# Attention schedule rework: a ten-slot probabilities ring, later PV and layer-norm transposes in layer 0, and a new merge order for slot heads and follow-up work

A Trainium2 kernel in raw Bass, reviewed for correctness before it was run.

## The reference

~~~python
import numpy as np
import jax
import jax.numpy as jnp
def _softmax(x, axis=-1):
    return jax.nn.softmax(x, axis=axis)
def _gelu(x):
    return jax.nn.gelu(x, approximate=True)
def _silu(x):
    return jax.nn.silu(x)
def _sigmoid(x):
    return jax.nn.sigmoid(x)
def _layernorm(x, axis=-1, eps=1e-05):
    m = jnp.mean(x, axis=axis, keepdims=True)
    v = jnp.var(x, axis=axis, keepdims=True)
    return (x - m) / jnp.sqrt(v + eps)
def _scatter_add(tgt, idx, src, axis=0):
    return tgt.at[idx].add(src)
def _segment_sum(src, seg, n):
    return jax.ops.segment_sum(src, seg, n)
kernel_name = 'mk_prb_d2_jaxref_r8_69645a'
def setup_inputs(seed: int=0):
    np.random.seed(seed)
    _w = jnp.asarray
    def _L0_attn_setup():
        import jax, jax.numpy as jnp
        import numpy as np
        EMBED = 512
        NUM_Q_HEADS = 32
        NUM_KV_HEADS = 8
        HEAD_DIM = EMBED // NUM_Q_HEADS
        N_REP = 4
        key = jax.random.key(seed)
        k_x, k_q, k_k, k_v, k_o = jax.random.split(key, 5)
        B, T = (2, 256)
        kv_dim = HEAD_DIM * NUM_KV_HEADS
        s = 1.0 / np.sqrt(EMBED)
        return {'x': jax.random.normal(k_x, (B, T, EMBED), dtype=jnp.float32), 'Wq': jax.random.normal(k_q, (EMBED, EMBED), dtype=jnp.float32) * s, 'Wk': jax.random.normal(k_k, (kv_dim, EMBED), dtype=jnp.float32) * s, 'Wv': jax.random.normal(k_v, (kv_dim, EMBED), dtype=jnp.float32) * s, 'Wo': jax.random.normal(k_o, (EMBED, EMBED), dtype=jnp.float32) * s}
    _L0_attn_in = _L0_attn_setup()
    def _L0_ffn_setup():
        import jax, jax.numpy as jnp
        import numpy as np
        HIDDEN_SIZE = 512
        D_FF = 4 * HIDDEN_SIZE
        BATCH, SEQ = (2, 256)
        key = jax.random.key(seed)
        k0, k1, k2, k3, k4 = jax.random.split(key, 5)
        scale = 0.02
        return {'hidden_states': jax.random.normal(k0, (BATCH, SEQ, HIDDEN_SIZE), dtype=jnp.float32), 'W1': jax.random.normal(k1, (HIDDEN_SIZE, D_FF), dtype=jnp.float32) * scale, 'fc1_bias': jax.random.normal(k2, (D_FF,), dtype=jnp.float32) * scale, 'W2': jax.random.normal(k3, (D_FF, HIDDEN_SIZE), dtype=jnp.float32) * scale, 'fc2_bias': jax.random.normal(k4, (HIDDEN_SIZE,), dtype=jnp.float32) * scale}
    _L0_ffn_in = _L0_ffn_setup()
    def _L1_attn_setup():
        import jax, jax.numpy as jnp
        import numpy as np
        HIDDEN = 512
        N_HEADS = 32
        N_KV = 8
        HEAD_DIM = HIDDEN // N_HEADS
        Q_PER_KV = N_HEADS // N_KV
        SEQ = 256
        ROPE_BASE = 1000000.0
        POS_SCALE = 1.0
        SM_SCALE = 1.0 / HEAD_DIM
        BLOCK = 64
        LOCAL_BLOCKS = 16
        VERT_STRIDE = 8
        def _blocksparse_mask(seq_len):
            nb = seq_len // BLOCK
            qb = np.arange(nb)[:, None]
            kb = np.arange(nb)[None, :]
            bmask = (kb <= qb) & ((qb - kb < LOCAL_BLOCKS) | ((kb + 1) % VERT_STRIDE == 0))
            emask = np.kron(bmask, np.ones((BLOCK, BLOCK), dtype=bool))
            i = np.arange(seq_len)
            emask &= i[:, None] >= i[None, :]
            return jnp.asarray(emask)
        def _rope(x, cos, sin):
            x1, x2 = jnp.split(x, 2, axis=-1)
            rot = jnp.concatenate([-x2, x1], axis=-1)
            return x * cos[None, :, None, :] + rot * sin[None, :, None, :]
        key = jax.random.key(seed)
        k1, k2, k3, k4, k5 = jax.random.split(key, 5)
        qkv_out = (N_HEADS + 2 * N_KV) * HEAD_DIM
        return {'hidden_states': jax.random.normal(k1, (1, SEQ, HIDDEN), dtype=jnp.float32), 'w_qkv': jax.random.normal(k2, (qkv_out, HIDDEN), dtype=jnp.float32) * 0.02, 'b_qkv': jnp.zeros((qkv_out,), dtype=jnp.float32), 'w_dense': jax.random.normal(k3, (HIDDEN, HIDDEN), dtype=jnp.float32) * 0.02, 'b_dense': jnp.zeros((HIDDEN,), dtype=jnp.float32)}
    _L1_attn_in = _L1_attn_setup()
    def _L1_ffn_setup():
        import jax, jax.numpy as jnp
        import numpy as np
        M = 512
        K = 512
        def _make_2to4_mask(key, shape):
            scores = jax.random.normal(key, shape)
            g = scores.reshape(shape[0], shape[1] // 4, 4)
            rank = jnp.argsort(jnp.argsort(-jnp.abs(g), axis=-1), axis=-1)
            return (rank < 2).reshape(shape).astype(jnp.float32)
        key = jax.random.key(seed)
        k_x, k_w12, k_b12, k_w3, k_b3, k_m = jax.random.split(key, 6)
        x = jax.random.normal(k_x, (4, 256, K), dtype=jnp.float32)
        w12_dense = jax.random.normal(k_w12, (2 * M, K), dtype=jnp.float32) * (1.0 / np.sqrt(K))
        mask12 = _make_2to4_mask(k_m, (2 * M, K))
        w12 = w12_dense * mask12
        b12 = jax.random.normal(k_b12, (2 * M,), dtype=jnp.float32) * 0.01
        w3 = jax.random.normal(k_w3, (M, M), dtype=jnp.float32) * (1.0 / np.sqrt(M))
        b3 = jax.random.normal(k_b3, (M,), dtype=jnp.float32) * 0.01
        return {'x': x, 'w12': w12, 'b12': b12, 'w3': w3, 'b3': b3}
    _L1_ffn_in = _L1_ffn_setup()
    _d = {'L0_attn_x': _L0_attn_in['x'], 'L0_attn_Wq': _L0_attn_in['Wq'], 'L0_attn_Wk': _L0_attn_in['Wk'], 'L0_attn_Wv': _L0_attn_in['Wv'], 'L0_attn_Wo': _L0_attn_in['Wo'], 'L0_ffn_W1': _L0_ffn_in['W1'], 'L0_ffn_fc1_bias': _L0_ffn_in['fc1_bias'], 'L0_ffn_W2': _L0_ffn_in['W2'], 'L0_ffn_fc2_bias': _L0_ffn_in['fc2_bias'], 'L1_attn_w_qkv': _L1_attn_in['w_qkv'], 'L1_attn_b_qkv': _L1_attn_in['b_qkv'], 'L1_attn_w_dense': _L1_attn_in['w_dense'], 'L1_attn_b_dense': _L1_attn_in['b_dense'], 'L1_ffn_w12': _L1_ffn_in['w12'], 'L1_ffn_b12': _L1_ffn_in['b12'], 'L1_ffn_w3': _L1_ffn_in['w3'], 'L1_ffn_b3': _L1_ffn_in['b3']}
    _x0 = _d['L0_attn_x']
    _d['L0_attn_x'] = jax.random.normal(jax.random.fold_in(jax.random.key(seed), 1), (4, 256, 512), dtype=_x0.dtype)
    del _x0
    return _d
def reference(L0_attn_x, L0_attn_Wq, L0_attn_Wk, L0_attn_Wv, L0_attn_Wo, L0_ffn_W1, L0_ffn_fc1_bias, L0_ffn_W2, L0_ffn_fc2_bias, L1_attn_w_qkv, L1_attn_b_qkv, L1_attn_w_dense, L1_attn_b_dense, L1_ffn_w12, L1_ffn_b12, L1_ffn_w3, L1_ffn_b3):
    def _L0_attn_ref(x, Wq, Wk, Wv, Wo):
        import jax, jax.numpy as jnp
        import numpy as np
        EMBED = 512
        NUM_Q_HEADS = 32
        NUM_KV_HEADS = 8
        HEAD_DIM = EMBED // NUM_Q_HEADS
        N_REP = 4
        B, T, C = x.shape
        q = (x @ Wq.T).reshape(B, T, NUM_Q_HEADS, HEAD_DIM).transpose(0, 2, 1, 3)
        k = (x @ Wk.T).reshape(B, T, NUM_KV_HEADS, HEAD_DIM).transpose(0, 2, 1, 3)
        v = (x @ Wv.T).reshape(B, T, NUM_KV_HEADS, HEAD_DIM).transpose(0, 2, 1, 3)
        k = jnp.repeat(k, N_REP, axis=1)
        v = jnp.repeat(v, N_REP, axis=1)
        scale = 1.0 / np.sqrt(HEAD_DIM).astype(np.float32)
        attn = jnp.einsum('bhqd,bhkd->bhqk', q, k) * scale
        attn = jax.nn.softmax(attn, axis=-1)
        out = jnp.einsum('bhqk,bhkd->bhqd', attn, v)
        out = out.transpose(0, 2, 1, 3).reshape(B, T, C)
        return out @ Wo.T
    def _L0_ffn_ref(hidden_states, W1, fc1_bias, W2, fc2_bias):
        import jax, jax.numpy as jnp
        import numpy as np
        HIDDEN_SIZE = 512
        D_FF = 4 * HIDDEN_SIZE
        BATCH, SEQ = (2, 256)
        orig_shape = hidden_states.shape
        x = hidden_states.astype(jnp.float32).reshape(-1, HIDDEN_SIZE)
        h = jax.nn.gelu(x @ W1 + fc1_bias)
        out = (h @ W2).reshape(orig_shape).astype(hidden_states.dtype)
        return out + fc2_bias
    def _L1_attn_ref(hidden_states, w_qkv, b_qkv, w_dense, b_dense):
        import jax, jax.numpy as jnp
        import numpy as np
        HIDDEN = 512
        N_HEADS = 32
        N_KV = 8
        HEAD_DIM = HIDDEN // N_HEADS
        Q_PER_KV = N_HEADS // N_KV
        SEQ = 256
        ROPE_BASE = 1000000.0
        POS_SCALE = 1.0
        SM_SCALE = 1.0 / HEAD_DIM
        BLOCK = 64
        LOCAL_BLOCKS = 16
        VERT_STRIDE = 8
        def _blocksparse_mask(seq_len):
            nb = seq_len // BLOCK
            qb = np.arange(nb)[:, None]
            kb = np.arange(nb)[None, :]
            bmask = (kb <= qb) & ((qb - kb < LOCAL_BLOCKS) | ((kb + 1) % VERT_STRIDE == 0))
            emask = np.kron(bmask, np.ones((BLOCK, BLOCK), dtype=bool))
            i = np.arange(seq_len)
            emask &= i[:, None] >= i[None, :]
            return jnp.asarray(emask)
        def _rope(x, cos, sin):
            x1, x2 = jnp.split(x, 2, axis=-1)
            rot = jnp.concatenate([-x2, x1], axis=-1)
            return x * cos[None, :, None, :] + rot * sin[None, :, None, :]
        B, S, _ = hidden_states.shape
        qkv = jnp.einsum('bsh,oh->bso', hidden_states, w_qkv) + b_qkv
        qkv = qkv.reshape(B, S, N_KV, Q_PER_KV + 2, HEAD_DIM)
        q = qkv[:, :, :, :Q_PER_KV].reshape(B, S, N_HEADS, HEAD_DIM)
        k = qkv[:, :, :, Q_PER_KV]
        v = qkv[:, :, :, Q_PER_KV + 1]
        inv_freq = 1.0 / ROPE_BASE ** (jnp.arange(0, HEAD_DIM, 2, dtype=jnp.float32) / HEAD_DIM)
        t = jnp.arange(S, dtype=jnp.float32) * POS_SCALE
        freqs = jnp.outer(t, inv_freq)
        emb = jnp.concatenate([freqs, freqs], axis=-1)
        cos, sin = (jnp.cos(emb), jnp.sin(emb))
        q = _rope(q, cos, sin)
        k = _rope(k, cos, sin)
        k = jnp.repeat(k, Q_PER_KV, axis=2)
        v = jnp.repeat(v, Q_PER_KV, axis=2)
        mask = _blocksparse_mask(S)
        scores = jnp.einsum('bqhd,bkhd->bhqk', q, k) * SM_SCALE
        scores = jnp.where(mask[None, None], scores, jnp.finfo(scores.dtype).min)
        probs = jax.nn.softmax(scores, axis=-1)
        ctx = jnp.einsum('bhqk,bkhd->bqhd', probs, v).reshape(B, S, HIDDEN)
        out = jnp.einsum('bsh,oh->bso', ctx, w_dense) + b_dense
        return out
    def _L1_ffn_ref(x, w12, b12, w3, b3):
        import jax, jax.numpy as jnp
        import numpy as np
        M = 512
        K = 512
        def _make_2to4_mask(key, shape):
            scores = jax.random.normal(key, shape)
            g = scores.reshape(shape[0], shape[1] // 4, 4)
            rank = jnp.argsort(jnp.argsort(-jnp.abs(g), axis=-1), axis=-1)
            return (rank < 2).reshape(shape).astype(jnp.float32)
        x12 = jnp.einsum('bsk,mk->bsm', x, w12) + b12
        x1, x2 = jnp.split(x12, 2, axis=-1)
        x4 = jax.nn.silu(x1) * x2
        return jnp.einsum('bsm,nm->bsn', x4, w3) + b3
    x = L0_attn_x
    xn = _layernorm(x, axis=-1)
    x = x + _L0_attn_ref(xn, L0_attn_Wq, L0_attn_Wk, L0_attn_Wv, L0_attn_Wo) + _L0_ffn_ref(xn, L0_ffn_W1, L0_ffn_fc1_bias, L0_ffn_W2, L0_ffn_fc2_bias)
    xn = _layernorm(x, axis=-1)
    x = x + _L1_attn_ref(xn, L1_attn_w_qkv, L1_attn_b_qkv, L1_attn_w_dense, L1_attn_b_dense) + _L1_ffn_ref(xn, L1_ffn_w12, L1_ffn_b12, L1_ffn_w3, L1_ffn_b3)
    return x
_drawn_inputs = setup_inputs
def setup_inputs(seed=0):
    import zlib
    import numpy as np
    out = dict(_drawn_inputs(seed))
    spreads = {'L1_attn_b_qkv': (0.0, 0.1), 'L1_attn_b_dense': (0.0, 0.1)}
    factors = {'L0_ffn_fc1_bias': 5.357, 'L0_ffn_fc2_bias': 2.883, 'L1_ffn_b12': 8.0, 'L1_ffn_b3': 6.458}
    for name, (base, spread) in spreads.items():
        noise = np.random.default_rng([zlib.crc32(name.encode()), seed]).standard_normal(out[name].shape)
        drawn = base * np.exp(spread * noise) if base else spread * noise
        out[name] = jnp.asarray(drawn.astype(out[name].dtype))
    for name, factor in factors.items():
        out[name] = (out[name] * factor).astype(out[name].dtype)
    return out
~~~

## The kernel before

This version passed the check below.

Parts that the change does not touch are left out, as marked.

~~~python
from contextlib import ExitStack
import numpy as np
import concourse.bass as bass
from concourse import mybir
F32 = mybir.dt.float32
F32R = mybir.dt.float32r
BF16 = mybir.dt.bfloat16
I32 = mybir.dt.int32
ALU = mybir.AluOpType
ACT = mybir.ActivationFunctionType
AX = mybir.AxisListType
P = 128
B, T, D = 4, 256, 512
HD = 16
NH, NKV = 32, 8
REP = NH // NKV
KT = D // P
QKV = (NH + 2 * NKV) * HD
S = 4
UH = NH // S
TT = T // P
NT = B * TT
LU = B * S
UNITS = 2 * LU
ROWS = 96
MROW = 96
EPS = 1e-5
SCALES = (1.0 / 4.0, 1.0 / 16.0)
MASKED = -1e38
GUESS = 0x5F3759DF
CHUNKS = (2048 // P, 512 // P)
PIECE = 512
RAW = 4
MT_SLOT = 5
RING = 3
ST_BANKS = (0, 1)
WORK_BANKS = (2, 3, 4, 5, 7)
PV_BANK = 6
HID = 4
HT = 4
COST = {"up": 681, "down": 681, "wo": 693, "qkv": 363, "xn": 440, "v": 220, "st": 233, "m": 235, "mt": 110, "pv": 995}
def halves(x):
    return {"up": 4, "down": 2, "wo": 4, "qkv": 8}.get(x[0], 1)
def parts(x):
    return [("part", x, p) for p in range(halves(x) - 1)] + [x]
def slot_of(n):
    return n % RING
def half_tiles(L, h):
    ns = sorted((B * L + 2 * h, B * L + 2 * h + 1), key=slot_of)
    return [TT * (n % B) + t for n in ns for t in range(TT)]
def cost(x):
    return COST.get((x[1] if x[0] == "part" else x)[0], 0)
def spread(slots, fill, weights):
    total = sum(map(cost, fill)) + sum(cost(x) for slot in slots for x in slot)
    done, k, upto = 0.0, 0, 0.0
    for slot, w in zip(slots, weights):
        upto += total * w / sum(weights)
        done += sum(map(cost, slot))
        while k < len(fill) and (cost(fill[k]) == 0 or done + cost(fill[k]) / 2 <= upto):
            slot.append(fill[k])
            done += cost(fill[k])
            k += 1
    slots[-1] += fill[k:]
    return slots
def followers(x):
    if x[0] == "xn":
        return [(1, ("drain", x))]
    if x[0] == "qkv" and direct(x):
        return [(1, ("drain", x)), (1, ("store",) + x[1:])]
    if x[0] == "qkv":
        return [(1, ("drain", x)), (2, ("turn", x)), (4, ("round", x)), (4, ("store",) + x[1:])]
    if x[0] == "up" and x[1] == 0 and x[2] % 2 == 1:
        c = x[2]
        if c == 1:
            return [(0, ("hidden", 0, 0)), (0, ("hidden", 0, 1)), (10, ("hidden_lo", 0, 0)), (11, ("hidden_lo", 0, 1))]
        return [(0, ("hidden", 0, c - 1)), (0, ("hidden", 0, c)), (1, ("hidden_lo", 0, c - 1)), (2, ("hidden_lo", 0, c))]
    if x[0] == "up" and x[1] == 1:
        c = x[2]
        if x[3] == 0:
            return [(0, ("gate", c))]
        return [(0, ("hidden", 1, c)), (2, ("hidden_hi", 1, c)), (3, ("hidden_lo", 1, c))]
    if x[0] == "down":
        return [(1, ("add",) + x[1:])]
    if x[0] == "split":
        return [(1, ("low", x))]
    return []
def with_followers(slots):
    due = [[] for _ in range(len(slots) + 5)]
    o = []
    for g, slot in enumerate(slots):
        head = [k for k, x in enumerate(slot) if x[0] in ("st", "m", "mt", "mrow")]
        cut = head[-1] + 1 if head else 0
        for x in slot[:cut] + due[g] + slot[cut:]:
            o.append(x)
            for d, y in followers(x):
                if d == 0:
                    o.append(y)
                else:
                    due[g + d].append(y)
    for left in due[len(slots):]:
        o += left
    return o
def split(L, what, *ks):
    return [("split", L, what, k) for k in ks]
def start_slots():
    o = [[("stats", 0, 0), ("root", 0, 0), ("rstd", 0, 0), ("ln", 0)] + split(0, "attn", 4, 5)]
    o += [[("xn", 0, 0), ("xn", 0, 1)] + split(0, "attn", 0, 1)]
    o += [[("stats", 0, 1), ("root", 0, 1), ("rstd", 0, 1), ("ln", 1)]]
    o += [parts(("qkv", 0, 2)) + split(0, "attn", 2, 3)]
    o += [parts(("qkv", 0, 0))]
    o += [[("xn", 1, 0), ("xn", 1, 1)] + split(0, "up", 0, 1)]
    o += [parts(("qkv", 0, 1)) + [("v", 0)]]
    o += [parts(("up", 0, 0, 0)) + [("load_q", 2), ("fill", 0)], parts(("up", 0, 1, 0))]
    ms = spread([[("m", 0, i)] for i in range(8)], parts(("qkv", 1, 2)), [1] * 8)
    later = parts(("qkv", 1, 0))
    ms += spread([[("m", 1, i)] for i in range(4)], later, [1] * 4)
    ms[1].append(("fill", 1))
    ms[4].append(("fill", 2))
    ms[7].append(("mrow", 0))
    ms[8] += [("mt", 0), ("load_bias",)]
    ms[9] += split(0, "up", 2, 3)
    ms[10] += split(0, "down", 0, 1)
    return o + ms
def unit_slots(u):
    L, v = divmod(u, LU)
    n, s = divmod(u, S)
    b = n - B * L
    slots = [[("st", u, i)] for i in range(8)]
    for i in range(8):
        if i < 4 and u + 1 < UNITS:
            slots[i].append(("m", u + 1, i + 4))
        if i >= 4 and u + 2 < UNITS:
            slots[i].append(("m", u + 2, i - 4))
        if i == MT_SLOT and u + 1 < UNITS:
            slots[i] += [("mt", u + 1), ("mrow", u + 1)]
    if s == 2 and n + 1 < 2 * B:
        slots[0].append(("load_k", n + 1, 0))
    if s == 0 and n > 0:
        slots[0].append(("load_k", n, 1))
    if 0 < u < UNITS - 2:
        slots[0].append(("load_q", u + 2))
    if u > 0:
        slots[1].append(("pv", u - 1, 1))
        slots[2].append(("norm", u - 1, 0))
        slots[3] += [("norm", u - 1, 1), ("norm", u - 1, 2)]
        slots[4].append(("norm", u - 1, 3))
        slots[5].append(("ctx", u - 1))
    slots[5].append(("pv", u, 0))
    if s == 0 and n > 0:
        slots[2].append(("v", n))
    fill = []
    if u < LU - 1:
        p = u + 1
        fill += parts(("up", 0, 2 * p, 0)) + parts(("up", 0, 2 * p + 1, 0))
    else:
        c, j = divmod(u - (LU - 1), 2)
        if c < 2 * CHUNKS[1]:
            fill += parts(("up", 1, c, j))
    if u == 0:
        slots[5].append(("bias",))
        slots[2].append(("stats", 0, 2, 0))
        slots[3].append(("stats", 0, 2, 1))
        for j in range(3):
            slots[4 + j].append(("newton", 0, 2, j))
    if u == 1:
        slots[2].append(("stats", 0, 3, 0))
        slots[3].append(("stats", 0, 3, 1))
        for j in range(3):
            slots[4 + j].append(("newton", 0, 3, j))
    if s == 0 and B <= n + 2 < 2 * B:
        c = n + 2 - B
        slots[2].append(("stats", 1, c, 0))
        slots[4].append(("stats", 1, c, 1))
        for j in range(3):
            slots[5 + j].append(("newton", 1, c, j))
    if s == 3 and n + 2 < 2 * B:
        for c in ((0, 1, 2) if n == 0 else (n + 2,)):
            slots[2 if n else 2 * c].append(("plus", c // B, TT * (c % B)))
            slots[4 if n else 2 * c + 1].append(("plus", c // B, TT * (c % B) + 1))
    if s == 2 and n + 2 < 2 * B:
        slots[2].append(("ln", n + 2))
        slots[4].append(("xn", n + 2, 0))
        slots[5].append(("xn", n + 2, 1))
    if u < LU:
        fill += [x for t in range(HT) for x in parts(("down", 0, u, t))]
    else:
        q, t = divmod(v - 3, 4)
        if 0 <= q < CHUNKS[1] - 1:
            fill += parts(("down", 1, q, t))
        if u == UNITS - 1:
            for t, i in enumerate((2, 3, 5, 6)):
                slots[i] += parts(("down", 1, q, t))
    if s == 3 and n + 2 < 2 * B:
        k = 4 if u == LU - 1 else len(fill)
        fill[k:k] = parts(("qkv", n + 2, 2))
    if s == 0 and 0 < n < 2 * B - 1:
        fill += parts(("qkv", n + 1, 0))
    if s == 2 and n + 1 < 2 * B:
        fill += parts(("qkv", n + 1, 1))
    if s == 1 and n > 0:
        k = 8 if u < LU else 0
        fill = fill[:k] + parts(("wo", n - 1, 0)) + parts(("wo", n - 1, 1)) + fill[k:]
    if u < LU - 2:
        slots[4] += split(0, "up", 2 * u + 4, 2 * u + 5)
    if 0 < u < LU:
        slots[1] += split(0, "down", 2 * u, 2 * u + 1)
    if u < S:
        slots[7] += split(0, "attn", 6 + u)
    if LU - 6 <= u < LU - 3:
        k = (2, 0, 1)[u - (LU - 6)]
        slots[7] += split(1, "attn", 2 * k, 2 * k + 1)
    if u in (LU + 1, LU + 2):
        k = 6 + 2 * (u - LU - 1)
        slots[3] += split(1, "attn", k)
        slots[7] += split(1, "attn", k + 1)
    if u == LU - 2:
        slots[5] += split(1, "up", 0, 1)
    if u >= LU and v < CHUNKS[1] * 4 - 2:
        slots[5] += split(1, "up", v + 2)
    if u >= LU and v % 4 == 2:
        slots[6] += split(1, "down", 2 * (v // 4), 2 * (v // 4) + 1)
    return spread(slots, fill, WEIGHTS[L])
WEIGHTS = ((1, 1, 1, 1.3, 1.3, 1, 1, 1), (1, 1, 1, 1.3, 1.3, 1, 1, 1))
def end_slots():
    u, n = UNITS - 1, 2 * B - 1
    a, b = parts(("wo", n, 0)), parts(("wo", n, 1))
    return [[("pv", u, 1), ("norm", u, 0), ("norm", u, 1), ("norm", u, 2), ("norm", u, 3), ("ctx", u)] + a[:3] + b[:3], a[3:] + b[3:]]
def program_order():
    slots = start_slots()
# ... lines 230 to 232 left out
    for tile in range(NT):
        k = max(k for k, x in enumerate(o) if adds_to(x) == (1, tile))
        rows = [j for j, x in enumerate(o) if j > k and x[0] == "mrow"]
        o.insert((rows[0] if rows else k) + 1, ("out", tile))
    return o
# ... lines 238 to 266 left out
def emptied_by(step):
    if step[0] in ("m", "mt", "v", "wo") or step[0] == "qkv" and not direct(step):
        return step
    if step[0] == "drain" and (step[1][0] == "xn" or direct(step[1])):
        return step[1]
    if step[0] == "add":
# ... lines 273 to 280 left out
def numbered(order, *kinds):
    return {x: k for k, x in enumerate(x for x in order if x[0] in kinds)}
def build(nc, x_in, attn_w, up_w, down_w, up_b, qkv_b, out_b, rope, out):
    order = program_order()
    wk = numbered(order, "m", "mt", "xn", "qkv", "v", "wo", "down")
    em = {x: k for k, x in enumerate(y for y in map(emptied_by, order) if y and y[0] != "up" and (y[0] != "qkv" or direct(y)))}
    cp = numbered(order, "xn", "qkv")
    sp = numbered(order, "split")
    pls = numbered(order, "plus")
    lows = [x[1] for x in order if x[0] == "low"]
    lo_dve = {x: k for k, x in enumerate(x for x in lows if low_on_dve(x))}
    lo_pool = {x: k for k, x in enumerate(x for x in lows if not low_on_dve(x))}
    stg = numbered(order, "store")
    stt = {("stats",) + x[1:]: k for x, k in numbered(order, "root").items()}
    ups = numbered(order, "up")
    hids = numbered(order, "hidden")
    hips = {x: k for k, x in enumerate(x for x in order if x[0] == "qkv" and x[1] >= B)}
    rounds = {x: k for k, x in enumerate(x[1] for x in order if x[0] == "round")}
    bank_of, before = work_banks(order, wk)
    add_before, latest = {}, {}
# ... lines 301 to 312 left out
    qscr = nc.dram_tensor("q_parts", (2 * B, S, 2 * HD, UH * T), F32, kind="Internal").ap()
    kscr = nc.dram_tensor("k_parts", (2 * B, 4, HD, NKV * T), F32, kind="Internal").ap()
    with ExitStack() as ctx:
        def sb(name, shape, dt=F32):
            return ctx.enter_context(nc.sbuf_tensor(name, shape, dt))
        def sem(name):
            return ctx.enter_context(nc.semaphore(name))
        banks = ctx.enter_context(nc.psum_tensor("banks", [P, 8, 512], F32))
        x_res = sb("x_res", [P, NT, D])
        w_qkv = sb("w_qkv", [P, 2, 3, KT, 2 * P], F32R)
        w_out = sb("w_out", [P, 2, S, D], F32R)
        raw = sb("raw", [P, RAW, PIECE])
        w_up = sb("w_up", [P, 2, 2, PIECE], F32R)
        w_down = sb("w_down", [P, 2, 2, PIECE], F32R)
        hid = sb("hid", [P, HID, 2, 512], F32R)
        hid_f = sb("hid_f", [P, 2, 512])
        xn = sb("xn", [P, TT, D])
        xnT = sb("xnT", [P, RING, 2, KT, T], F32R)
        q_sb = sb("q_sb", [P, RING, UH, T], F32R)
        k_sb = sb("k_sb", [P, NKV, T], F32R)
        v_t = sb("v_t", [P, 2, T])
        v_sb = sb("v_sb", [P, TT, NKV, 2 * HD])
        stage = sb("stage", [P, 2, 2, 2, T], F32R)
        probs = sb("probs", [P, 8, 512])
        neg_max = sb("neg_max", [P, S, UH, TT])
        max_t = sb("max_t", [TT * UH, 2, P], F32R)
        o_tok = sb("o_tok", [P, 2 * T])
        o_rec = sb("o_rec", [P, 16])
        o_div = sb("o_div", [P, T])
        o_t = sb("o_t", [P, T])
        ctxT = sb("ctxT", [P, 2, S, T], F32R)
        qkv_v = sb("qkv_v", [P, 2, T])
        rot_a = sb("rot_a", [P, 2, T])
        rot_b = sb("rot_b", [P, 2, T])
        table = sb("table", [P, 2, T])
        bias_qkv = sb("bias_qkv", [P, QKV // P])
        bias_up = sb("bias_up", [P, 24])
        bias_out = sb("bias_out", [P, 2, D])
        ident = sb("ident", [P, P])
        zero = sb("zero", [P, 1])
        mask_qk = sb("mask_qk", [P, T])
        bn = sb("bn", [P, NT, 6])
        mv = sb("mv", [P, NT, 2])
        var_e = sb("var_e", [P, NT])
        dev = sb("dev", [P, NT])
# ... lines 358 to 388 left out
        mask_done = sem("mask_done")
        pv_done = sem("pv_done")
        o_turned = sem("o_turned")
        o_inverted = sem("o_inverted")
# ... lines 393 to 406 left out
        out_done = sem("out_done")
        def st_index(u, i):
            return 8 * u + i
        def unit(u):
# ... lines 411 to 472 left out
        IDENT, K_ZERO, ONES_V, ALL_MADE, EARLY = 3, 4, 5, 8, 6
        block = ctx.enter_context(nc.Block())
        @block.sync
        def _(sp_):
# ... lines 477 to 485 left out
            for x in order:
# ... lines 487 to 517 left out
                if x[0] == "load_q":
# ... lines 519 to 522 left out
                    if u >= RING:
                        sp_.wait_ge(st_filled, st_index(u - RING, 7) + 1)
                    for e in range(2):
                        sp_.dma_start(q_sb[32 * e:32 * e + 32, u % RING, :, :].rearrange("p g t -> p (g t)").bitcast(F32),
                                      qscr[n, s]).then_inc(q_loaded[u % RING], 16)
                if x[0] == "load_k":
# ... lines 529 to 531 left out
                    if n:
                        sp_.wait_ge(st_filled, st_index(S * (n - 1) + 2 * f + 1, 7) + 1)
                    g = slice(4 * f * T, (4 * f + 4) * T)
                    sp_.dma_start(k_sb[0:4 * HD, 4 * f:4 * f + 4, :].rearrange("p g t -> p (g t)").bitcast(F32),
                                  kscr[n].rearrange("q d x -> (q d) x")[:, g]).then_inc(k_loaded[f], 16)
                if x[0] == "mrow":
                    u = x[1]
                    sp_.wait_ge(wk_emptied, em[("mt", u)] + 1)
                    if u >= RING:
                        sp_.wait_ge(st_filled, st_index(u - RING, 7) + 1)
                    sp_.dma_start(q_sb[MROW:MROW + 1, u % RING, :, :].rearrange("o h t -> o (h t)").bitcast(F32),
                                  max_t[:, u % 2, :].bitcast(F32)).then_inc(m_loaded[u % RING], 16)
# ... lines 544 to 553 left out
        def _(pool):
# ... lines 555 to 586 left out
            def in_order():
                pool.wait_ge(*done[0])
            for x in order:
                if x[0] == "low":
                    x = x[1]
                    k = sp[x]
                    if x in lo_pool:
                        _, to = piece(*x[1:])
                        pool.wait_ge(hi_split, k + 1)
                        in_order()
                        nc.gpsimd.tensor_tensor(to[1], raw[:, k % RAW, :], to[0].bitcast(F32),
                                                ALU.subtract).then_inc(lo_split_pool, 1)
                        done[0] = (lo_split_pool, lo_pool[x] + 1)
                    if k == EARLY + 1:
                        pool.wait_ge(first_q[0], 64)
                        for j in range(RAW):
                            load(EARLY + 2 + j)
                    elif EARLY + 2 <= k and k + RAW < len(pieces) or k in (EARLY - RAW, EARLY - RAW + 1):
                        load(k + RAW)
                if x[0] == "st" and x[1] >= LU:
                    _, u, i = x
                    tri = probs[:, i, 0:512 if i < 4 else 2 * P].rearrange("p (r t) -> p r t", r=2)[:, :, 0:P]
                    pool.wait_ge(exp_done, st_index(u, i) + 1)
                    in_order()
                    nc.gpsimd.affine_select(out=tri, in_=tri, compare_op=ALU.is_ge, fill=0.0, base=0,
                                            pattern=[[0, 2], [1, P]], channel_multiplier=-1).then_inc(mask_done, 1)
                    done[0] = (mask_done, st_index(u - LU, i) + 1)
                if x[0] == "bias":
                    pool.wait_ge(bias_loaded, 48)
                    in_order()
                    nc.gpsimd.tensor_tensor(bias_out[:, 1, :], bias_out[:, 1, :], bias_more, ALU.add).then_inc(bias_summed, 1)
                    done[0] = (bias_summed, 1)
                if x[0] == "plus":
                    _, L, tile = x
                    n, t = B * L + tile // TT, tile % TT
                    pool.wait_ge(ln_done, TT * n + t + 1)
                    if add_before[x]:
                        wait_tile_sum(pool, add_before[x])
                    in_order()
                    nc.gpsimd.tensor_tensor(x_res[:, tile, :], x_res[:, tile, :], bias_out[:, L, :], ALU.add).then_inc(plus_done, 1)
                    done[0] = (plus_done, pls[x] + 1)
                if x[0] == "ctx":
                    u = x[1]
# ... lines 630 to 658 left out
        def _(pe):
# ... lines 660 to 663 left out
            def three(out_ap, lhs, rhs, first, stop, **kw):
                for j, (a, b_) in enumerate(((0, 0), (1, 0), (0, 1))):
                    mm = nc.tensor.matmul(out_ap, lhs(a), rhs(b_), start=first and j == 0, stop=stop and j == 2, **kw)
                return mm
            pe.wait_ge(made, IDENT)
            for step in order:
# ... lines 670 to 673 left out
                def mine(groups):
                    w = len(groups) // count
                    return groups[part * w:part * w + w]
                if x[0] == "xn":
                    _, n, t = x
                    k = work(x)
                    pe.wait_ge(ln_done, TT * n + t + 1)
                    for c in range(KT):
                        mm = nc.tensor.transpose(banks[:, k, c * P:c * P + P], xn[:, t, c * P:c * P + P], ident[:, :])
                    mm.then_inc(wk_filled, 1)
                if x[0] == "qkv":
                    _, n, pair = x
                    k = work(x) if opens else bank_of[x]
                    if opens:
                        pe.wait_ge(wk_emptied, em[("xn", n, 1)] + 1)
                        wait_low_part(pe, ("split", n // B, "attn", 2 * pair + 1))
                    for j, c in mine([(j, c) for j in range(2) for c in range(KT)]):
# ... lines 691 to 695 left out
                if x[0] == "v":
# ... lines 697 to 699 left out
                    for t in range(TT):
                        mm = nc.tensor.transpose(banks[:, k, t * P:t * P + P], v_t[:, n % 2, t * P:t * P + P], ident[:, :])
                    mm.then_inc(wk_filled, 1)
                if x[0] == "m":
# ... lines 704 to 720 left out
                    for r in range(2):
                        mm = nc.tensor.matmul(banks[:, k, r * T:r * T + w],
                                              q_sb[0:ROWS, u % RING, 2 * g + r, t * P:t * P + P], k_sb[0:ROWS, 4 * f + g, 0:w],
                                              start=r == 0, stop=r == 1, skip_group_check=True)
                    mm.then_inc(wk_filled, 1)
                if x[0] == "mt":
                    u = x[1]
                    n, s, f = unit(u)
                    k = work(x)
                    pe.wait_ge(wk_emptied, em[("m", u, 7)] + 1)
                    nc.tensor.transpose(banks[0:TT * UH, k, 0:P], neg_max[:, s, :, :].rearrange("p h t -> p (h t)"),
                                        ident[:, :]).then_inc(wk_filled, 1)
                if x[0] == "st":
                    _, u, i = x
                    n, s, f = unit(u)
                    t, g = divmod(i, 4)
                    k = st_index(u, i)
                    bank_k = ST_BANKS[k % 2]
                    if k >= 2:
                        pe.wait_ge(exp_done, k - 1)
# ... lines 741 to 744 left out
                    keys = k_sb[0:MROW + 1, 4 * f + g, t * P:t * P + P]
                    bank = banks[:, bank_k, :].rearrange("p (r t) -> p r t", r=2)
                    if n < B or t == 0:
                        mm = nc.tensor.matmul(bank, keys, q_sb[0:MROW + 1, u % RING, 2 * g:2 * g + 2, :], start=True, stop=True)
                    else:
                        later = banks[:, bank_k, 0:2 * P].rearrange("p (r t) -> p r t", r=2)
                        mm = nc.tensor.matmul(later, keys, q_sb[0:MROW + 1, u % RING, 2 * g:2 * g + 2, P:], start=True, stop=True)
                    mm.then_inc(st_filled, 1)
                if x[0] == "pv":
                    _, u, t = x
                    n, s, f = unit(u)
                    if n < B:
                        pe.wait_ge(exp_done, st_index(u, 4 * t + 3) + 1)
                    else:
                        pe.wait_ge(mask_done, st_index(u - LU, 4 * t + 3) + 1)
                    if t == 0 and u:
                        pe.wait_ge(o_turned, u)
                    if t == 0 and s == 0:
                        pe.wait_ge(wk_emptied, em[("v", n)] + 1)
                    for g in range(4):
                        o = banks[32 * g:32 * g + 32, PV_BANK, :]
                        p_ = probs[:, 4 * t + g, :]
                        if n >= B and t == 1:
                            o = o.rearrange("p (r t) -> p r t", r=2)[:, :, P:2 * P]
                            p_ = p_[:, 0:2 * P].rearrange("p (r t) -> p r t", r=2)
                        mm = nc.tensor.matmul(o, v_sb[:, t, 4 * f + g, :], p_, start=t == 0, stop=t == 1,
                                              skip_group_check=True)
                    mm.then_inc(pv_done, 1)
                if x[0] == "wo":
                    _, n, t = x
                    k = work(x) if opens else bank_of[x]
                    pe.wait_ge(ctx_lo, S * n + part + 1)
                    if opens:
                        wait_low_part(pe, ("split", n // B, "attn", 9))
                    for s in mine(range(S)):
                        mm = three(banks[:, k, :], lambda h: ctxT[:, h, s, t * P:t * P + P],
                                   lambda h: w_out[:, h, s, :], s == 0, s == S - 1)
                    if closes:
                        mm.then_inc(wk_filled, 1)
                if x[0] == "up":
                    _, L, c, j = x
                    n0, n1 = sorted((B * L + 2 * (c // CHUNKS[L]), B * L + 2 * (c // CHUNKS[L]) + 1), key=slot_of)
                    a, b_ = slot_of(n0), slot_of(n1)
                    slot = (c + j) % 2 if L == 0 else j
                    k = work(x) if opens else bank_of[x]
                    if opens:
                        wait_low_part(pe, ("split", L, "up", c if L == 0 else 2 * c + j))
                        for n in (n0, n1):
                            pe.wait_ge(wk_emptied, em[("xn", n, 1)] + 1)
                    for q in mine(range(KT)):
                        mm = three(banks[:, k, :].rearrange("p (n t) -> p n t", n=2),
                                   lambda e: w_up[:, slot, e, q * P:q * P + P],
                                   lambda e: xnT[:, a:b_ + 1:b_ - a, e, q, :], q == 0, q == KT - 1)
                    if closes:
                        mm.then_inc(up_done, 1)
                if x[0] == "down":
# ... lines 801 to 806 left out
                    for e in mine(range(2)):
                        c = 2 * p + e
                        mm = three(banks[:, k, :], lambda h: hid[:, c % HID, h, t * P:t * P + P],
                                   lambda h: w_down[:, c % 2, h, :], e == 0, e == 1, skip_group_check=True)
                    if closes:
                        mm.then_inc(wk_filled, 1)
        @block.scalar
        def _(act):
            for x in order:
                if x[0] == "split":
                    k = sp[x]
                    _, to = piece(*x[1:])
                    act.wait_ge(raw_loaded[k % RAW], 16 * (k // RAW + 1))
                    wait_weights_free(act, *x[1:])
                    nc.scalar.copy(to[0], raw[:, k % RAW, :]).then_inc(hi_split, 1)
                if x[0] == "fill":
                    act.wait_ge(made, 1)
                    nc.scalar.copy(q_sb[64:ROWS, x[1], :, :].rearrange("p g t -> p (g t)"),
                                   zero[64:ROWS, :].to_broadcast([ROWS - 64, UH * T])).then_inc(q_zeroed, 1)
                if x[0] == "root":
                    k = stt[("stats",) + x[1:]]
                    tiles = stat_tiles(x)
                    t = slice(tiles[0], tiles[-1] + 1)
                    act.wait_ge(var_ready, k + 1)
                    nc.scalar.activation(dev[:, t], var_e[:, t], ACT.Sqrt).then_inc(dev_ready, 1)
                if x[0] == "xn":
                    _, n, t = x
                    act.wait_ge(wk_filled, wk[x] + 1)
                    if n >= RING and t == 0:
                        m = n - RING
                        act.wait_ge(wk_filled, max(wk[("qkv", m, j)] for j in range(3)) + 1)
                        act.wait_ge(up_done, ups[up_last[m // B, m % B // 2]] + 1)
                    nc.scalar.copy(xnT[:, slot_of(n), 0, :, t * P:t * P + P],
                                   banks[:, bank_of[x], :].rearrange("p (k t) -> p k t", k=KT)).then_inc(wk_copied, 1)
                if x[0] == "qkv":
                    _, n, pair = x
                    k = stg[("store", n, pair)]
                    w = 2 if pair < 2 else 1
                    bank = banks[:, bank_of[x], :].rearrange("p (j t) -> p j t", j=2)
                    act.wait_ge(wk_filled, wk[x] + 1)
                    if n < B:
                        wait_stage_free(act, k)
                        ins = nc.scalar.copy(stage[:, k % 2, 0, 0:w, :], bank[:, 0:w, :])
                    else:
                        act.wait_ge(c_loaded, 48)
                        if hips[x]:
                            act.wait_ge(rot_cos, hips[x])
                            act.wait_ge(rot_done, hips[x])
                        for j in range(w):
                            ins = nc.scalar.activation(qkv_v[:, j, :], bank[:, j, :], ACT.Identity,
                                                       bias=bias_qkv[:, 2 * pair + j:2 * pair + j + 1])
                    if pair == 2:
                        if n > 1:
                            act.wait_ge(wk_filled, wk[("v", n - 2)] + 1)
                        if n < B:
                            ins = nc.scalar.copy(v_t[:, n % 2, :], bank[:, 1, :])
                        else:
                            ins = nc.scalar.activation(v_t[:, n % 2, :], bank[:, 1, :], ACT.Identity, bias=bias_qkv[:, 5:6])
                    ins.then_inc(wk_copied, 1)
                if x[0] == "round":
                    x = x[1]
                    _, n, pair = x
                    k = stg[("store", n, pair)]
                    w = 2 if pair < 2 else 1
                    act.wait_ge(rot_done, hips[x] + 1)
                    wait_stage_free(act, k)
                    nc.scalar.copy(stage[:, k % 2, 0, 0:w, :], rot_b[:, 0:w, :]).then_inc(rot_hi, 1)
                if x[0] == "st":
                    _, u, i = x
                    n, s, f = unit(u)
                    t = i // 4
                    k = st_index(u, i)
                    act.wait_ge(st_filled, k + 1)
                    if u:
                        act.wait_ge(pv_done, 2 * (u - 1) + t + 1)
                    w = 2 * P if n >= B and t == 1 else 512
                    nc.scalar.activation(probs[:, i, 0:w], banks[:, ST_BANKS[k % 2], 0:w], ACT.Exp,
                                         scale=SCALES[n // B]).then_inc(exp_done, 1)
                if x[0] == "ctx":
                    u = x[1]
                    n, s, f = unit(u)
                    act.wait_ge(o_back, u + 1)
                    if n and s == 0:
                        act.wait_ge(wk_filled, wk[("wo", n - 1, 1)] + 1)
                    nc.scalar.copy(ctxT[:, 0, s, :], o_t[:, :]).then_inc(ctx_hi, 1)
                if x[0] == "hidden" and x[1] == 0:
                    c = x[2]
                    bank = banks[:, bank_of["up", 0, c, 0], :]
                    act.wait_ge(up_done, ups["up", 0, c, 0] + 1)
                    act.wait_ge(c_loaded, 48)
                    if c >= HID:
                        wait_pair_used(act, (0, (c - HID) // 2))
                    if c >= 2:
                        act.wait_ge(lo_done, c - 1)
                    bias = bias_up[:, c % CHUNKS[0]:c % CHUNKS[0] + 1]
                    nc.scalar.activation(hid[:, c % HID, 0, :], bank, ACT.Gelu_apprx_tanh, bias=bias).then_inc(hi_done, 1)
                    nc.scalar.activation(hid_f[:, c % 2, :], bank, ACT.Gelu_apprx_tanh, bias=bias).then_inc(full_done, 1)
                if x[0] == "gate":
                    c = x[1]
                    k = 2 * CHUNKS[0] + c
                    act.wait_ge(up_done, ups["up", 1, c, 0] + 1)
                    if c:
                        act.wait_ge(full_done, k)
                    else:
                        act.wait_ge(lo_done, k - 1)
                    cc = 16 + c % CHUNKS[1]
                    nc.scalar.activation(hid_f[:, 0, :], banks[:, bank_of["up", 1, c, 0], :], ACT.Silu,
                                         bias=bias_up[:, cc:cc + 1]).then_inc(gate_done, 1)
                if x[0] == "hidden_hi":
                    _, L, c = x
                    k = hids[("hidden", L, c)]
                    act.wait_ge(full_done, k + 1)
                    m_, c_ = chunk_at(k - HID)
                    wait_pair_used(act, (m_, c_ // 2))
                    nc.scalar.copy(hid[:, c % HID, 0, :], hid_f[:, 1, :]).then_inc(hi_done, 1)
        @block.vector
        def _(dve):
# ... lines 924 to 928 left out
            for x in order:
# ... lines 930 to 936 left out
                if x[0] == "stats":
                    L = x[1]
# ... lines 939 to 977 left out
                if x[0] == "ln":
                    n = x[1]
                    for t in range(TT):
                        tile = TT * (n % B) + t
                        if n:
                            dve.wait_ge(wk_filled, wk[("xn", n - 1, t)] + 1)
                        nc.vector.tensor_scalar(xn[:, t, :], x_res[:, tile, :], mv[:, tile, 0:1], rstd[:, tile:tile + 1],
                                                ALU.subtract, ALU.mult).then_inc(ln_done, 1)
# ... lines 986 to 1021 left out
                if x[0] == "v":
# ... lines 1023 to 1026 left out
                    if n:
                        dve.wait_ge(pv_done, 2 * S * n)
                    nc.vector.tensor_copy(v_sb[:, :, :, 0:HD],
                                          banks[:, bank_of[x], 0:TT * P].rearrange("p (t g d) -> p t g d", t=TT, g=NKV)
                                          ).then_inc(wk_emptied, 1)
                if x[0] == "m":
# ... lines 1033 to 1036 left out
                    if n:
                        dve.wait_ge(wk_filled, wk[("mt", u - S)] + 1)
                    w = T if n < B or t == 1 else P
                    if n >= B:
# ... lines 1041 to 1052 left out
                if x[0] == "mt":
# ... lines 1054 to 1057 left out
                    nc.vector.tensor_scalar(max_t[:, u % 2, :], banks[0:TT * UH, bank_of[x], 0:P],
                                            1.0 if u < LU else -1.0, None, ALU.mult).then_inc(wk_emptied, 1)
                if x[0] == "norm":
                    _, u, k = x
                    if k == 0:
                        dve.wait_ge(pv_done, 2 * u + 2)
                        if u:
                            dve.wait_ge(o_divided, u)
                        nc.vector.transpose(o_tok[:, :], banks[:, PV_BANK, :]).then_inc(o_turned, 1)
                    by = o_tok[:, :].rearrange("p (r q c) -> p r q c", r=2, q=8)
                    if k == 1:
# ... lines 1069 to 1111 left out
_PERM_HEAD = [[4 * (4 * (s // 2) + g) + 2 * (s % 2) + r for g in range(4) for r in range(2)] for s in range(S)]
# ... lines 1113 to 1146 left out
def kernel(**inputs):
# ... lines 1148 to 1151 left out
    a = {k: nc.dram_tensor(f"in_{k}", v.shape, F32, kind="ExternalInput").ap() for k, v in arrays.items()}
    out = nc.dram_tensor("out", (B, T, D), F32, kind="ExternalOutput").ap()
# ... lines 1154 to 1158 left out
~~~

## The change

The change lets the exponentials run further ahead of the PV matmuls by turning `probs` from eight fixed slots into a ring of `PROBS = 10`, indexed by the running score number. In layer 0 the first PV half of a unit moves to slot 1 of the next unit, where the second half already stands, which takes PV off the path behind the current unit's scores. The `xn` transposes of layer 0 move one slot later. `load_k` and `load_q` join the leading group of a slot, so these prefetches are issued ahead of follow-up work carried over from earlier slots.

~~~diff
--- before.py
+++ after.py
@@ -30,8 +30,9 @@
 GUESS = 0x5F3759DF
 CHUNKS = (2048 // P, 512 // P)
 PIECE = 512
 RAW = 4
+PROBS = 10
 MT_SLOT = 5
 RING = 3
 ST_BANKS = (0, 1)
 WORK_BANKS = (2, 3, 4, 5, 7)
@@ -87,9 +88,9 @@
 def with_followers(slots):
     due = [[] for _ in range(len(slots) + 5)]
     o = []
     for g, slot in enumerate(slots):
-        head = [k for k, x in enumerate(slot) if x[0] in ("st", "m", "mt", "mrow")]
+        head = [k for k, x in enumerate(slot) if x[0] in ("st", "m", "mt", "mrow", "load_k", "load_q")]
         cut = head[-1] + 1 if head else 0
         for x in slot[:cut] + due[g] + slot[cut:]:
             o.append(x)
             for d, y in followers(x):
@@ -139,14 +140,15 @@
         slots[0].append(("load_k", n, 1))
     if 0 < u < UNITS - 2:
         slots[0].append(("load_q", u + 2))
     if u > 0:
-        slots[1].append(("pv", u - 1, 1))
+        slots[1] += [("pv", u - 1, t) for t in range(0 if u <= LU else 1, 2)]
         slots[2].append(("norm", u - 1, 0))
         slots[3] += [("norm", u - 1, 1), ("norm", u - 1, 2)]
         slots[4].append(("norm", u - 1, 3))
         slots[5].append(("ctx", u - 1))
-    slots[5].append(("pv", u, 0))
+    if u >= LU:
+        slots[5].append(("pv", u, 0))
     if s == 0 and n > 0:
         slots[2].append(("v", n))
     fill = []
     if u < LU - 1:
@@ -178,10 +180,10 @@
             slots[2 if n else 2 * c].append(("plus", c // B, TT * (c % B)))
             slots[4 if n else 2 * c + 1].append(("plus", c // B, TT * (c % B) + 1))
     if s == 2 and n + 2 < 2 * B:
         slots[2].append(("ln", n + 2))
-        slots[4].append(("xn", n + 2, 0))
-        slots[5].append(("xn", n + 2, 1))
+        slots[5 if L == 0 else 4].append(("xn", n + 2, 0))
+        slots[6 if L == 0 else 5].append(("xn", n + 2, 1))
     if u < LU:
         fill += [x for t in range(HT) for x in parts(("down", 0, u, t))]
     else:
         q, t = divmod(v - 3, 4)
@@ -332,9 +334,9 @@
         k_sb = sb("k_sb", [P, NKV, T], F32R)
         v_t = sb("v_t", [P, 2, T])
         v_sb = sb("v_sb", [P, TT, NKV, 2 * HD])
         stage = sb("stage", [P, 2, 2, 2, T], F32R)
-        probs = sb("probs", [P, 8, 512])
+        probs = sb("probs", [P, PROBS, 512])
         neg_max = sb("neg_max", [P, S, UH, TT])
         max_t = sb("max_t", [TT * UH, 2, P], F32R)
         o_tok = sb("o_tok", [P, 2 * T])
         o_rec = sb("o_rec", [P, 16])
@@ -604,9 +606,9 @@
                     elif EARLY + 2 <= k and k + RAW < len(pieces) or k in (EARLY - RAW, EARLY - RAW + 1):
                         load(k + RAW)
                 if x[0] == "st" and x[1] >= LU:
                     _, u, i = x
-                    tri = probs[:, i, 0:512 if i < 4 else 2 * P].rearrange("p (r t) -> p r t", r=2)[:, :, 0:P]
+                    tri = probs[:, st_index(u, i) % PROBS, 0:512 if i < 4 else 2 * P].rearrange("p (r t) -> p r t", r=2)[:, :, 0:P]
                     pool.wait_ge(exp_done, st_index(u, i) + 1)
                     in_order()
                     nc.gpsimd.affine_select(out=tri, in_=tri, compare_op=ALU.is_ge, fill=0.0, base=0,
                                             pattern=[[0, 2], [1, P]], channel_multiplier=-1).then_inc(mask_done, 1)
@@ -762,9 +764,9 @@
                     if t == 0 and s == 0:
                         pe.wait_ge(wk_emptied, em[("v", n)] + 1)
                     for g in range(4):
                         o = banks[32 * g:32 * g + 32, PV_BANK, :]
-                        p_ = probs[:, 4 * t + g, :]
+                        p_ = probs[:, st_index(u, 4 * t + g) % PROBS, :]
                         if n >= B and t == 1:
                             o = o.rearrange("p (r t) -> p r t", r=2)[:, :, P:2 * P]
                             p_ = p_[:, 0:2 * P].rearrange("p (r t) -> p r t", r=2)
                         mm = nc.tensor.matmul(o, v_sb[:, t, 4 * f + g, :], p_, start=t == 0, stop=t == 1,
@@ -876,12 +878,12 @@
                     n, s, f = unit(u)
                     t = i // 4
                     k = st_index(u, i)
                     act.wait_ge(st_filled, k + 1)
-                    if u:
-                        act.wait_ge(pv_done, 2 * (u - 1) + t + 1)
+                    if k >= PROBS:
+                        act.wait_ge(pv_done, (k - PROBS) // 4 + 1)
                     w = 2 * P if n >= B and t == 1 else 512
-                    nc.scalar.activation(probs[:, i, 0:w], banks[:, ST_BANKS[k % 2], 0:w], ACT.Exp,
+                    nc.scalar.activation(probs[:, k % PROBS, 0:w], banks[:, ST_BANKS[k % 2], 0:w], ACT.Exp,
                                          scale=SCALES[n // B]).then_inc(exp_done, 1)
                 if x[0] == "ctx":
                     u = x[1]
                     n, s, f = unit(u)
~~~

## The check

The check is the build for the chip, then a run in the instruction-level simulator with its race detector on. The run must end, and the outputs must be finite and agree with the reference within bounds. The ways it can end:

A. it passes
B. a data race: two accesses to the same memory (SBUF, PSUM or DRAM) that nothing orders, a PSUM bank conflict among them
C. a semaphore race: a wait that different increments can meet, or an increment or clear that is not ordered with a wait and can change what the wait sees
D. deadlock or hang: instructions wait on each other for ever, whether the build finds the cycle, the simulator stops, or the run times out
E. NaN or inf turns up in an output or on the way
F. wrong values: finite, but they differ from the reference by more than the check allows
G. a read of memory that was never written or still holds another tile's data, or an access out of bounds
H. the build refuses the kernel: no space, an operand or instruction that the hardware rules do not allow, or a check of the builder such as low-precision accumulation
I. the chip stops the program with an error

## The review, before the run

**Probs ring.** ACT writes slot `k % PROBS`, Pool masks `st_index(u, i) % PROBS`, and PE reads `st_index(u, 4 * t + g) % PROBS`. All three use the same index.
- The previous owner of the slot is score k-10, consumed by PV group (k-10)//4. `act.wait_ge(pv_done, (k - PROBS) // 4 + 1)` waits for exactly that group.
- With k = 8u+i, i = 0,1 need pv(u-2,1), i = 2..5 need pv(u-1,0), and i = 6,7 need pv(u-1,1).
- In layer 0 both halves of pv(u-1) follow st(u,1) and precede st(u,2) on PE, so ten slots just suffice and there is no cycle.
- In layer 1 pv(u,0) stays in slot 5 and pv(u,1) comes in slot 1 of u+1, which also works.

**PV list.** For u <= 16 slot 1 gets both halves of u-1. From u = 16 slot 5 gets pv(u,0). Each half appears once and in order, so the `pv_done` counts hold. At the handover, unit 16 runs pv(15,0), pv(15,1), then pv(16,0).

**PV bank and v_sb.** pv(u,0) waits for `o_turned` >= u, which comes from norm(u-1,0) in slot 2 of unit u, now well before it. v(n) in slot 2 of unit 4n waits for `pv_done` >= 8n. The last of those is in slot 1, so this is safe.

**xn moved.** In layer 0 the transposes sit in slots 5 and 6 and the drains in slots 6 and 7. The first users, qkv(2,2) in unit 3, up(0,16) in unit 7, qkv(4,2) in unit 11 and up(1,0) in unit 15, come a unit later. This is safe.

**SBUF.** `probs` grows by 4 KiB per partition. The visible tiles add up to about 219 KiB of the 224 KiB active, with some declarations hidden. The old version already held about 215 KiB and passed, so a refusal is possible but unlikely.

**Merge order in `with_followers`.** This place deserves the least trust. The cut falls after the *last* head item, so a `load_q` late in a slot pulls everything before it ahead of `due[g]`.

In steady state the loads stand in slot 0 and their stores are older:
- load_q(4(n+1)) is in unit 4n+2, and its qkv(n+1,0) is in unit 4n.
- load_q(4(n+1)+2) is in unit 4n+4, and its qkv(n+1,1) is in unit 4n+2.
- load_k(n+2,0) is in unit 4n+6, and its qkv(n+2,2) is in unit 4n+3.

The start is different. Start slot 6 is `parts(("qkv", 0, 1)) + [("v", 0)]`. Start slot 7 is `parts(("up", 0, 0, 0)) + [("load_q", 2), ("fill", 0)]`. The followers of a direct qkv are `(1, ("drain", x)), (1, ("store",) + x[1:])`, so store(0,1) is due in slot 7.

Before the change slot 7 had no head item and cut was 0, giving store(0,1), the up parts, then load_q(2). Now `load_q` is at index 4 and cut is 5. The order becomes four up parts, load_q(2), drain, store(0,1).

load_q(2) reads `qscr[n, s]` with n = 0, s = 2. Pairs are two 128-column chunks, so chunk 2 belongs to pair 1, which is exactly what store(0,1) writes. The load must wait on that store's completion. The Trainium skill's DMA page says a dependent DMA is ordered only by waiting on the earlier one's semaphore.

The stores appear to be issued by the same `sync` loop, in the hidden lines just before `load_q`. ACT's code has none. Each engine runs its own stream in order, so sync would stop at load_q(2), waiting for a store further down its own queue.

`q_loaded[2]` then never rises, so unit 2's m and st steps stall and everything behind them stops. Two hidden facts limit certainty: which engine issues the stores, and the exact wait at lines 519 to 522. Stores on Pool would avoid the cycle. With sync issuing both and the wait missing, the load would read `qscr[0, 2]` before store(0,1) had written it.

Chances: A 8%, B 3%, C 1%, D 81%, E 1%, F 1%, G 1%, H 4%, I 0%.

Forecast: D.

## The result

The version deadlocked.

~~~text
DeadlockException: Deadlock detected!
simulate(): machine quiescent with 23 timeline(s) still parked — deadlock:
  core 0 I-1603: parked on DeviceAcquire { device: Engine { engine: PE, component: WAIT_STAGE }, role: OTHER, parts: DeviceParts { mask: 65535, mode: 0 } }
  core 0 I-1603: parked on SemWait { wait: SyncWait { sync_type: semaphore, id: 132, ant_name: Some("m_loaded0"), wait_mode: sem_ge_imm, wait_value: Some(16), wait_reg: None }, receive_overhead_ns: 29 }
  core 0 I-1605: parked on DeviceAcquire { device: Engine { engine: PE, component: WAIT_STAGE }, role: OTHER, parts: DeviceParts { mask: 65535, mode: 0 } }
  core 0 I-1606: parked on DeviceAcquire { device: Engine { engine: PE, component: WAIT_STAGE }, role: OTHER, parts: DeviceParts { mask: 65535, mode: 0 } }
  core 0 I-1609: parked on DeviceAcquire { device: Engine { engine: PE, component: WAIT_STAGE }, role: OTHER, parts: DeviceParts { mask: 65535, mode: 0 } }
  core 0 I-480: parked on SemWait { wait: SyncWait { sync_type: semaphore, id: 115, ant_name: Some("hi_split"), wait_mode: sem_ge_imm, wait_value: Some(13), wait_reg: None }, receive_overhead_ns: 8 }
  core 0 I-5816: parked on SemWait { wait: SyncWait { sync_type: semaphore, id: 125, ant_name: Some("staged0"), wait_mode: sem_ge_imm, wait_value: Some(32), wait_reg: None }, receive_overhead_ns: 8 }
  core 0 I-5818: parked on DeviceAcquire { device: Engine { engine: Activation, component: WAIT_STAGE }, role: OTHER, parts: DeviceParts { mask: 65535, mode: 0 } }
  core 0 I-5820: parked on DeviceAcquire { device: Engine { engine: Activation, component: WAIT_STAGE }, role: OTHER, parts: DeviceParts { mask: 65535, mode: 0 } }
  core 0 I-5822: parked on DeviceAcquire { device: Engine { engine: Activation, component: WAIT_STAGE }, role: OTHER, parts: DeviceParts { mask: 65535, mode: 0 } }
  core 0 I-5824: parked on DeviceAcquire { device: Engine { engine: Activation, component: WAIT_STAGE }, role: OTHER, parts: DeviceParts { mask: 65535, mode: 0 } }
  core 0 I-5827: parked on DeviceAcquire { device: Engine { engine: Activation, component: WAIT_STAGE }, role: OTHER, parts: DeviceParts { mask: 65535, mode: 0 } }
  core 0 I-7443: parked on SemWait { wait: SyncWait { sync_type: semaphore, id: 122, ant_name: Some("wk_filled"), wait_mode: sem_ge_imm, wait_value: Some(24), wait_reg: None }, receive_overhead_ns: 7 }
  core 0 I-7445: parked on DeviceAcquire { device: Engine { engine: DVE, component: WAIT_STAGE }, role: OTHER, parts: DeviceParts { mask: 65535, mode: 0 } }
[cut]
~~~

## The repair

A later version passed the same check. Against the failing version:

~~~diff
--- before.py
+++ after.py
@@ -83,19 +83,19 @@
     if x[0] == "down":
         return [(1, ("add",) + x[1:])]
     if x[0] == "split":
         return [(1, ("low", x))]
     return []
 def with_followers(slots):
     due = [[] for _ in range(len(slots) + 5)]
     o = []
     for g, slot in enumerate(slots):
-        head = [k for k, x in enumerate(slot) if x[0] in ("st", "m", "mt", "mrow", "load_k", "load_q")]
+        head = [k for k, x in enumerate(slot) if x[0] in ("st", "m", "mt", "mrow")]
         cut = head[-1] + 1 if head else 0
         for x in slot[:cut] + due[g] + slot[cut:]:
             o.append(x)
             for d, y in followers(x):
                 if d == 0:
                     o.append(y)
                 else:
                     due[g + d].append(y)
     for left in due[len(slots):]:
@@ -129,23 +129,23 @@
     slots = [[("st", u, i)] for i in range(8)]
     for i in range(8):
         if i < 4 and u + 1 < UNITS:
             slots[i].append(("m", u + 1, i + 4))
         if i >= 4 and u + 2 < UNITS:
             slots[i].append(("m", u + 2, i - 4))
         if i == MT_SLOT and u + 1 < UNITS:
             slots[i] += [("mt", u + 1), ("mrow", u + 1)]
     if s == 2 and n + 1 < 2 * B:
-        slots[0].append(("load_k", n + 1, 0))
+        slots[0].insert(0, ("load_k", n + 1, 0))
     if s == 0 and n > 0:
-        slots[0].append(("load_k", n, 1))
+        slots[0].insert(0, ("load_k", n, 1))
     if 0 < u < UNITS - 2:
-        slots[0].append(("load_q", u + 2))
+        slots[0].insert(0, ("load_q", u + 2))
     if u > 0:
         slots[1] += [("pv", u - 1, t) for t in range(0 if u <= LU else 1, 2)]
         slots[2].append(("norm", u - 1, 0))
         slots[3] += [("norm", u - 1, 1), ("norm", u - 1, 2)]
         slots[4].append(("norm", u - 1, 3))
         slots[5].append(("ctx", u - 1))
     if u >= LU:
         slots[5].append(("pv", u, 0))
     if s == 0 and n > 0:
~~~

## Which parts matter

Each of these was run through the same check:

- only the part of the repair at lines 92 to 92 (from `head = [k for k, x in enumerate(slot) if x[0] in ("st", "m", "mt", "mr`) of the failing version: passed the check
- only the part of the repair at lines 138 to 142 (from `slots[0].append(("load_k", n + 1, 0))`) of the failing version: deadlocked, as before

## Why

The fault is in `with_followers`, in the widened list `("st", "m", "mt", "mrow", "load_k", "load_q")`. The function emits `slot[:cut] + due[g] + slot[cut:]`, and `cut` falls after the last listed item in the slot. Everything before that item therefore moves ahead of the follow-up work due in that slot.

In the unit slots the loads stand in slot 0, behind `st` and `m`. Start slot 7 is different: `parts(("up", 0, 0, 0)) + [("load_q", 2), ("fill", 0)]`. Start slot 6 holds qkv(0,1), whose followers `drain` and `store` fall due one slot later, in slot 7.

With the old list slot 7 had no head item and `cut` was 0. The order was drain, store(0,1), four `up` steps, load_q(2). With the new list `load_q` sits at index 4 and `cut` is 5. The order becomes four `up` steps, load_q(2), drain, store(0,1).

load_q(2) reads `qscr[n, s]` with n = 0 and s = 2, the chunk that pair 1, and so store(0,1), writes. In sync's code order load_q(2) now comes first, store(0,1) later and mrow(0) later still. Sync waits at load_q(2) for a store that it issues further down its own stream. The store code and the wait are in left-out lines. That sync issues the store is inferred, and sync's own parked entry is not in the printed part of the message.

The printed entries fit this.
- **PE** is parked on `m_loaded0` >= 16. The first increment of that semaphore is mrow(0), which sync never reaches, so PE stands at st(0,0).
- **DVE** waits for `wk_filled` >= 24. The start slots hold 23 counted works: xn 4, qkv 5, v 1, m 12, mt 1. Work number 23, the 24th, is m(1,4), which follows st(0,0) on PE.
- **ACT** waits for `staged0` >= 32. The stores in order are (0,2), (0,0), (0,1), (1,2), (1,0), so stage slot 0 belongs to numbers 0, 2 and 4. If each store adds 16, 32 means store(0,1) has finished, and the waiter is the copy of qkv(1,0).
- **Pool** waits for `hi_split` >= 13. The start slots hold twelve splits, and the thirteenth is in unit 0, slot 4, which ACT has not reached. Pool is thus past the place of store(0,1), which speaks against Pool being its issuer.

The repair at line 92 takes `load_k` and `load_q` out of the list. Alone it passed. It is a cure, because store(0,1) is again issued before the load that needs it and the load keeps its place after the data.

The three `slots[0].insert(0, ...)` lines have nothing to do with the deadlock; alone they deadlocked as before. They serve the original aim of issuing the unit prefetches early. That failing run also isolates the start slot. With the unit loads at the front of slot 0, `st` and `m` already set the cut there, so load_q(2) in start slot 7 is the only visible place where the widened list still changes the order.

The `probs` ring, the moved PV steps and the later `xn` steps stay in the version that passed.

The evidence does not settle the exact semaphore and value that sync was parked on, nor the number of DMAs per store.

## On a chip

It would hang on a chip too: the Trainium skill's overview says each engine has its own instruction stream and engines meet only through semaphores, and its page on debugging hangs lists unsatisfiable semaphore waits as a cause of kernel hangs. This also rests on the inference that sync issues the store; no chip run is shown.

## The review in hindsight

The review named the fault and chose the right letter. The deciding step was to apply the new `cut` rule to the start slots as well as to the steady state: "The order becomes four up parts, load_q(2), drain, store(0,1)." It then compared which step writes `qscr[0, 2]` with which step reads it, and asked which engine issues both. It stated that the issuer and the wait were in left-out lines.

One consequence was placed too late: "`q_loaded[2]` then never rises, so unit 2's m and st steps stall". Sync also issues mrow, and mrow(0) in `ms[7]` stands behind load_q(2) in the same stream. PE therefore stops already at unit 0, on `m_loaded0`, before it needs `q_loaded[2]`. Listing what else sync issues after the stuck step would have shown this. The forecast does not change.

## What to carry to other kernels

When a change alters a rule that merges or reorders a schedule, apply the new rule to every list it is called on, including the start-up slots, where loads may stand much closer to the stores that feed them. For each load moved earlier, find the store that writes its source and check that the store still comes first if one engine issues both. Then list everything else behind the stuck step on that engine, because the first wait a tool reports may belong to one of those steps.
